# A change to a kernel

A Trainium2 kernel in raw Bass. Each change is traced through the code before it is run; then its result is given, and at the end why.

## The inputs

From the reference program:

~~~python
kernel_name = 'mk_seq_postln_d2_jaxref_r4_633cd6'
~~~

The reference program's inputs, by name, type and shape:

~~~text
L0_attn_x: float32 [4, 1024, 256]
L0_attn_A: float32 [16]
L0_attn_W_b: float32 [16, 256]
L0_attn_b_b: float32 [16]
L0_attn_W_c: float32 [256, 16]
L0_attn_b_c: float32 [256]
L0_attn_D: float32 [256]
L0_attn_W_t: float32 [1, 256]
L0_attn_b_t: float32 [1]
L0_attn_W_o: float32 [256, 256]
L0_attn_b_o: float32 [256]
L0_ffn_Wg: float32 [256, 8]
L0_ffn_W1: float32 [8, 256, 512]
L0_ffn_b1: float32 [8, 512]
L0_ffn_W2: float32 [8, 512, 256]
L0_ffn_b2: float32 [8, 256]
L1_attn_ln_w: float32 [256]
L1_attn_ln_b: float32 [256]
L1_attn_W_qkv: float32 [256, 768]
L1_attn_b_qkv: float32 [768]
L1_attn_W_proj: float32 [256, 256]
L1_attn_b_proj: float32 [256]
L1_ffn_w_gate: float32 [704, 256]
L1_ffn_w_up: float32 [704, 256]
L1_ffn_w_down: float32 [256, 704]
~~~

## The kernel

This version passes the check below. Parts that the changes do not touch are left out, as marked.

~~~python
from contextlib import ExitStack
import numpy as np
import concourse.bass as bass
from concourse import mybir
F32 = mybir.dt.float32
F32R = mybir.dt.float32r
U32 = mybir.dt.uint32
ALU = mybir.AluOpType
ACT = mybir.ActivationFunctionType
AX = mybir.AxisListType
P = 128
B, S, D = 4, 1024, 256
N = 16
TT = S // P
DC = D // P
HALF = 512
NH = S // HALF
E, HID = 8, 512
HC = HID // P
HEADS, DH = 16, 16
NP = HEADS // 2
NB = 4
CH = P // DH
KT = S // P
STACK = 3 * DH
MROWS = STACK + 2
ROW = 64
LEAD, START = 12, 6
EARLY = 2
SOON, LATER = 1, 4
I = 704
IH = I // 2
BLK = 16
IC = (I + P - 1) // P
WP = 88
WT = I // WP
LN_EPS = 1e-5
STEP = float(2 ** 22 + 16)
BIG = 3.0e38
ST = 256
SA = ST // P
TILES = 2 * B * S // ST + E - 1
T2 = 2 * TT
NG = B * TT // T2
DW = D + E
COLS = TILES * SA
I32 = mybir.dt.int32
class Flow:
    def __init__(self, sem, per):
        self.sem, self.per, self.seen = sem, per, 0
    def inc(self, ins, times=1, by=1):
        ins.then_inc(self.sem, by)
        self.seen += times * by
    def wait(self, eng, b, n, ahead=0):
        eng.wait_ge(self.sem, b * self.per + (ahead * self.per + n))
class Count:
    def __init__(self, sem):
        self.sem, self.seen = sem, 0
    def inc(self, ins, by=1):
        ins.then_inc(self.sem, by)
        self.seen += by
    def wait(self, eng, n):
        eng.wait_ge(self.sem, n)
def transformer(nc, xT, state_cols, WtT, WbT, Wc4, WoT, Dv, bo, sel, Wg, W1, b1, W2, b2, rev,
                lnw_d, lnb_d, Wqkv, bqkv_d, Wproj, bproj, w_gate, w_up, w_down, ident_d, out):
    ctx = ExitStack()
    with ctx:
        def sb(name, shape, dt=F32):
            return ctx.enter_context(nc.sbuf_tensor(name, shape, dt))
        def sem(name):
            return ctx.enter_context(nc.semaphore(name))
        ident = sb("ident", [P, P])
        Gm = sb("Gm", [P, DC, DW])
        Hz = sb("Hz", [P, B, DW])
# ... lines 75 to 86 left out
        X = sb("X", [P, TT, D])
        XT = sb("XT", [P, DC, S])
# ... lines 89 to 139 left out
        tmp1 = sb("tmp1", [P, TILES, HC])
        Qs = sb("Qs", [P, NB, S], F32R)
        Ks = sb("Ks", [P, NB, S], F32R)
        Qh = sb("Qh", [P, DC, S], F32R)
        Kh = sb("Kh", [P, DC, S], F32R)
        Ql1 = sb("Ql1", [P, S], F32R)
        Kl1 = sb("Kl1", [P, S], F32R)
        V = sb("V", [P, KT, HEADS, 32])
        Pb = sb("Pb", [P, 2, 4, HALF])
        OT = sb("OT", [P, 4, S])
        MX = sb("MX", [P, 2, 2, TT, 2])
        NM = sb("NM", [P, 2, TT])
        NMs = sb("NMs", [P, 2, 2, TT], F32R)
        MR = sb("MR", [4 * TT, 2, P], F32R)
# ... lines 154 to 179 left out
        GT = XT[:, 0, 0:HALF].rearrange("p (c o n) -> p c o n", c=DC, o=DC)
        HmT = XT[:, 1, 0:D].rearrange("p (o n) -> p o n", o=DC)
        Hm = XT[:, 1, D:2 * D]
        XN = Vf[:, 2 * S:4 * S].rearrange("p (t d) -> p t d", t=TT)
        Xin = XT[:, :, :].rearrange("p c s -> p (c s)").rearrange("p (t d) -> p t d", t=TT)
        Y1, Y2 = (v.rearrange("p (t d) -> p t d", t=TT) for v in (Qhf, Khf))
        R, ZN = Y1, Y2
        OP = OTf.rearrange("p (u n) -> p u n", u=NP)
        Ql = [OT[:, 3, :], Ql1[:, :]]
        Kl = [OT[:, 2, :], Kl1[:, :]]
        ON = [Pb[:, k, 0, 0:D] for k in range(2)]
        MT = XT
        XQ = Pf[0]
        OB = XQ.rearrange("p (t d) -> p t d", t=TT)
        XW = Pf[1][:, TT * D // 2:]
        SGb, Hb, qn_h, qm_h, HQ = (OTf[:, k * I:(k + 1) * I] for k in range(5))
        HT = Pf[1][:, 0:IC * P].rearrange("p (c n) -> p c n", c=IC)
        XM = [XW[:, 2 * D:4 * D], OTf[:, 5 * I:5 * I + 2 * D]]
# ... lines 198 to 200 left out
        PS = ctx.enter_context(nc.psum_tensor("PS", [P, 8, HALF], F32))
        def h_dram(name, shape):
            return nc.dram_tensor(name, shape, F32, kind="Internal").ap()
# ... lines 204 to 218 left out
        UN = 2 * TT * 2
        SLOTS = NP * UN + NP
        STK, KST = 16 * 12, 16 * 3
        flows = dict(
            **{f"gat{g}": 16 * 4 for g in range(4)}, xin=16, cp=1, svc=1, y1=TT, y2=TT,
            ve=1, rs=2, nm=1, vel=2, rsl=4, nml=2, zn=TT, xn=1, xw=TT, xa=TT - 2 + TT // 2, xd=2 + TT // 2, x2=1, vm=1, trp=4 + 2, xt=4 + 2, xl=TT - 3,
            qkp=8, qka=8, qkv=8, vp=TT, vv=TT, **{f"stk{k}": NP // NB * STK - (0 if k else KST) for k in range(NB)}, kst=KST, mrow=16 * 2 * NP,
            slp=SLOTS, sld=SLOTS, nms=NP,
            bp=2 * KT * NP, ex=2 * KT * NP, pv=KT * NP, ov=NP,
# ... lines 228 to 231 left out
        F = {k: Flow(sem("f_" + k), v) for k, v in flows.items()}
        CHAIN, AHEAD = 132, 13
        F["ahead"].per = AHEAD
        F["chain"].per = CHAIN
        C = {k: Count(sem("c_" + k)) for k in (
# ... lines 237 to 240 left out
        def hold(eng, name):
            eng.sem_inc(spare[name], 1)
        def unit_slot(n):
            return n + (1 + max(0, n - UN - LATER) // UN if n >= UN + SOON else 0)
        def turn_slot(p):
            if p + 1 == NP:
                return SLOTS - 1
            return UN * (p + 1) + (LATER if p else SOON) + p
        def slot_bank(i):
            return (4, 5, 6, 0, 1, 2)[i % 6] if i < UN else 4 + (i - UN) % 3
        def value_bank(t):
            return (4, 7)[t] if t < EARLY else (3, 7)[t % 2]
        def slot_free(i):
            before = [k for k in range(max(0, i - 8), i) if slot_bank(k) == slot_bank(i)]
            return before[-1] + 1 if before else 0
# ... lines 256 to 264 left out
        WN = [Khf[0:WP, :].rearrange("p (t k) -> p t k", t=WT),
# ... lines 266 to 277 left out
        N_CONST, N_LATE = 16 * 10, 16 * 8
        N_TURNS = (4, 8, len(turns))
        w_tile = [12 + n for n in range(4)] + [22 + n for n in range(4)] + [32 + n for n in range(6)]
        @block.sync
        def _(sp):
            def load(dst, src, done=s_const):
                sp.dma_start(dst, src).then_inc(done, 16)
# ... lines 285 to 291 left out
            load(sel_sb[:, :], sel)
            load(ident[:, :], ident_d)
            load(wg_sb[:, :, :], Wg.rearrange("(c p) n -> p c n", p=P))
            for b in range(B):
# ... lines 296 to 304 left out
            def load_ffn(w, src):
                sp.dma_start(WN[w], src.rearrange("(t p) k -> p t k", p=WP if w < 2 else P)).then_inc(s_wld[w], 16)
# ... lines 307 to 310 left out
            def load_w1(k):
                e = sp.value_load(tab[0:1, k:k + 1], min_val=0, max_val=E - 1)
                if k >= 2:
                    sp.wait_ge(C["hp"].sem, HC * (k - 1))
                C["w1a" if k % 2 == 0 else "w1b"].inc(sp.dma_start(
                    W1t[k % 2], W1[bass.ds(e, 1), :, :].rearrange("o (c p) n -> p (o c) n", p=P)), by=16)
                return e
            def load_w2(k, e):
                if k >= 2:
                    sp.wait_ge(C["yp"].sem, SA * (k - 1))
                if k == 0:
                    sp.wait_ge(C["ix"].sem, 2)
                C["w2a" if k % 2 == 0 else "w2b"].inc(sp.dma_start(
                    W2t[k % 2], W2[bass.ds(e, 1), :, :].rearrange("o (c p) n -> p (o c) n", p=P)), by=16)
                if k >= 2:
                    sp.wait_ge(C["ye"].sem, k - 1)
                C["b2a" if k % 2 == 0 else "b2b"].inc(sp.dma_start(
                    b2t[k % 2], b2[bass.ds(e, 1), :].to_broadcast([P, D])), by=16)
            def store_y(k):
                sp.wait_ge(C["ye"].sem, k + 1)
                C["sta" if k % 2 == 0 else "stb"].inc(sp.dma_start(
                    y_slot[k * ST:(k + 1) * ST, :].rearrange("(a p) d -> p a d", p=P), Ym[k % 2]), by=16)
# ... lines 333 to 348 left out
            for k in range(NB):
                for a in range(2):
                    sp.dma_start(Ks[ROW * a + STACK:ROW * a + MROWS, k, :].bitcast(F32), ones[:, :]).then_inc(s_one, 16)
            with sp.Fori(0, B) as b:
                def stack(p):
# ... lines 354 to 356 left out
                    if p >= NB:
                        F["bp"].wait(sp, b, 2 * KT * (p - NB + 1))
                    for dst, high, parts in ((Qs, Qh, (0, 1, 0)), (Ks, Kh, (0, 0, 1))):
                        low = Ql if dst is Qs else Kl
                        if p == 0:
                            F["qkv"].wait(sp, b, 2 if dst is Qs else 4)
                        for a in range(1 if p == 0 and dst is Ks else 2):
                            h = 2 * p + a
                            c, r = h // CH, (h % CH) * DH
                            hi, lo = high[r:r + DH, c, :].bitcast(F32), low[c][r:r + DH, :].bitcast(F32)
                            for row, part in enumerate(parts):
                                at = ROW * a + row * DH
                                F[f"stk{k}"].inc(sp.dma_start(dst[at:at + DH, k, :].bitcast(F32), lo if part else hi), by=16)
                def maxima_row(p):
                    F["sld"].wait(sp, b, turn_slot(p) + 1)
                    if p >= NB:
                        F["bp"].wait(sp, b, 2 * KT * (p - NB + 1))
                    hold(sp, "sp")
                    for a in range(2):
                        r, at = ROW * a + STACK, 2 * a * TT
                        F["mrow"].inc(sp.dma_start(
                            Qs[r:r + 2, p % NB, :].rearrange("o (t q) -> o t q", t=TT).bitcast(F32),
                            MR[at:at + 2 * TT, p % 2, :].bitcast(F32)), by=16)
                for p in range(NB):
# ... lines 381 to 388 left out
        def _(pool):
# ... lines 390 to 408 left out
            pool.wait_ge(C["py"].sem, 1)
            def fetch(b):
                F["xin"].inc(pool.dma_start(
                    Xin, x_mid.rearrange("(n p) d -> p n d", p=P)[:, bass.ds(b * TT, TT), :]), by=16)
                F["cp"].inc(pool.tensor_copy(posb[:, :, :], posy[:, bass.ds(b, 1), :, :].rearrange("p o k t -> p (o k) t")))
                F["svc"].inc(pool.tensor_copy(svb[:, :, :], sv[:, bass.ds(b, 1), :, :].rearrange("p o k t -> p (o k) t")))
            def gathers(groups):
                for g in groups:
                    for t in (2 * g, 2 * g + 1):
                        for k, dst in enumerate((Y1, Y2)):
                            F[f"gat{g}"].inc(pool.indirect_dma_start(
                                dst[:, t, :], None, y_slot[:, :], bass.IndirectOffsetOnAxis(posb[:, k, t:t + 1], 0)), by=16)
            def residual(b, ahead):
                F["xw"].wait(pool, b, TT, ahead)
                hold(pool, "pool")
                F["xn"].inc(pool.tensor_copy(X[:, :, :], XN))
            def first_keys(b, ahead):
                F["qkv"].wait(pool, b, 4, ahead)
                hold(pool, "pool")
                for row, part in enumerate((Kh[DH:2 * DH, 0, :].bitcast(F32), Kh[DH:2 * DH, 0, :].bitcast(F32), Kl[0][DH:2 * DH, :].bitcast(F32))):
                    at = ROW + row * DH
                    F["kst"].inc(pool.dma_start(Ks[at:at + DH, 0, :].bitcast(F32), part), by=16)
            def value_ones(b, ahead):
                F["xn"].wait(pool, b, 1, ahead)
                hold(pool, "pool")
                F["vm"].inc(pool.memset(V[:, :, :, DH:32], 1.0))
            def sequence(b, more):
                if more:
                    F["vv"].wait(pool, b, TT)
                    F[f"stk{NB - 1}"].wait(pool, b, NP // NB * STK)
                    hold(pool, "pool")
# ... lines 440 to 484 left out
            with pool.Fori(0, B - 1) as b:
                sequence(b, True)
            sequence(B - 1, False)
            pool.wait_ge(s_one, 1 + 16 * 2 * NB)
        @block.scalar
        def _(act):
            act.preload_act_table_set("natural_log_exp_and_others")
            act.wait_ge(s_const, N_CONST)
            act.wait_ge(C["gt"].sem, 1)
            C["gte"].inc(act.activation(XT[:, 0, 0:HALF], PS[:, 4, :], ACT.Copy))
            act.wait_ge(s_proT, 1)
            C["hm"].inc(act.activation(Hm, PS[:, 7, 0:D], ACT.Copy))
# ... lines 497 to 529 left out
            def x_turned(k):
                act.wait_ge(C["tp"].sem, k + 1)
                if k >= 2:
                    act.wait_ge(C["hp"].sem, HC * (k - 1))
                C["te"].inc(act.activation(XTm[k % 2], PS[:, 0, :].rearrange("p (c n) -> p c n", c=DC), ACT.Copy))
# ... lines 535 to 550 left out
            def ahead_root(b, ahead):
                F["ve"].wait(act, b, 1, ahead)
                F["rs"].inc(act.activation(lnv[:, :, :], ve[:, :, :], ACT.Ln))
                F["rs"].wait(act, b, 1, ahead)
                F["rs"].inc(act.activation(y0[:, :, :], lnv[:, :, :], ACT.Exp, scale=-0.5))
            def next_rows(b, ahead, rows):
                F["nm"].wait(act, b, 1, ahead)
                hold(act, "act")
                for t in rows:
                    F["zn"].inc(act.activation(ZN[:, t, :], R[:, t, :], ACT.Identity, scale=rstd[:, 1, t:t + 1], bias=nmr[:, 1, t:t + 1]))
            def next_residual(rows):
                for t in rows:
                    F["xw"].inc(act.activation(XN[:, t, :], R[:, t, :], ACT.Identity, scale=rstd[:, 0, t:t + 1], bias=nmr[:, 0, t:t + 1]))
            def turned(b, ahead):
                for u in range(4):
                    c, th = u // 2, u % 2
                    F["trp"].wait(act, b, u + 1, ahead)
                    F["xt"].inc(act.activation(XT[:, c, th * HALF:(th + 1) * HALF], PS[:, u, :], ACT.Identity,
                                               scale=lnw[:, c:c + 1], bias=lnb[:, c:c + 1]))
            def qk_evac(b, ahead, units):
                for u in units:
                    F["qkp"].wait(act, b, u + 1, ahead)
                    c, w, th = u // 4, (u % 4) // 2, u % 2
                    dst = (Kh if w else Qh)[:, c, th * HALF:(th + 1) * HALF]
                    F["qka"].inc(act.activation(dst, PS[:, u % 4, :], ACT.Identity,
                                                bias=bqkv[:, w * DC + c:w * DC + c + 1]))
            def sequence(b, more):
                def evac_o(p):
                    F["pv"].wait(act, b, KT * (p + 1))
                    F["ov"].inc(act.activation(OP[:, p, :], PS[:, 7, :], ACT.Copy))
                def late_root(i):
                    F["vel"].wait(act, b, i + 1)
                    F["rsl"].inc(act.activation(ll[:, :], vl[:, :], ACT.Ln))
                    F["rsl"].wait(act, b, 2 * i + 1)
                    F["rsl"].inc(act.activation(yl[:, :], ll[:, :], ACT.Exp, scale=-0.5))
                def late_rows(i, rows):
                    F["nml"].wait(act, b, i + 1)
                    hold(act, "act")
                    for t in rows:
                        F["xa"].inc(act.activation((OB if i else X)[:, t, :], R2[:, t, :], ACT.Identity, scale=rl[:, t:t + 1], bias=nl[:, t:t + 1]))
                qk_evac(b, 0, range(3, 8))
                for t in range(TT):
                    F["vp"].wait(act, b, t + 1)
                    if t == TT // 2:
                        F["xn"].wait(act, b, 1)
                        hold(act, "act")
                    F["vv"].inc(act.activation(V[:, t, :, 0:DH], PS[:, value_bank(t), 0:D].rearrange("p (h d) -> p h d", d=DH),
                                               ACT.Copy))
                for p in range(NP):
# ... lines 600 to 629 left out
                def silu(t):
                    F["gup"].wait(act, b, t + 1)
                    if t:
                        F["hh"].wait(act, b, t)
                    F["sg"].inc(act.activation(SGb.rearrange("p (a n) -> p a n", a=2), PS[:, 0:2, 0:IH], ACT.Silu))
# ... lines 635 to 674 left out
            with act.Fori(0, B - 1) as b:
                sequence(b, True)
            sequence(B - 1, False)
        @block.tensor
        def _(pe):
            pe.wait_ge(s_const, N_CONST)
            for b in range(B):
                for c in range(DC):
                    pe.matmul(PS[32 * b:32 * b + 32, 7, 0:D], wc_sb[:, c, :], wo_sb[:, c, :], start=(c == 0), stop=False)
                ins = pe.matmul(PS[32 * b:32 * b + 32, 7, 0:D], sel_sb[:, :], bo_sb[:, :], start=False, stop=True)
            ins.then_inc(s_proT, 1)
            pe.wait_ge(s_pro, 6)
            for c in range(DC):
                for o in range(DC):
                    ins = pe.transpose(PS[:, 4, (c * DC + o) * P:(c * DC + o + 1) * P], Gm[:, c, o * P:(o + 1) * P], ident[:, :])
            C["gt"].inc(ins)
            for c in range(DC):
# ... lines 692 to 694 left out
            for m, w in enumerate((wt_sb, wb_sb)):
                for h in range(NH):
                    for c in range(DC):
                        for b in range(B):
                            ins = pe.matmul(PS[32 * b:32 * b + 32, 2 * m + h, :], w[:, c, :],
                                            xTb[b][:, c, h * HALF:(h + 1) * HALF], start=(c == 0), stop=(c == DC - 1),
                                            skip_group_check=True)
            ins.then_inc(s_proT, 1)
            pe.wait_ge(C["hm"].sem, 1)
            for o in range(DC):
                ins = pe.transpose(PS[:, 6, o * P:(o + 1) * P], Hm[:, o * P:(o + 1) * P], ident[:, :])
            C["ht"].inc(ins)
            pe.wait_ge(C["gte"].sem, 1)
            pe.wait_ge(C["wgc"].sem, 1)
            for c in range(DC):
                for o in range(DC):
                    ins = pe.matmul(PS[:, 5, (c + 1) * E:(c + 2) * E], GT[:, c, o, :], wgc[:, o, :], start=(o == 0), stop=(o == DC - 1))
            C["gw"].inc(ins)
            pe.wait_ge(C["hte"].sem, 1)
            pe.wait_ge(C["gw"].sem, 2)
            for o in range(DC):
                ins = pe.matmul(PS[:, 5, 4 * E:5 * E], HmT[:, o, :], wgc[:, o, :], start=(o == 0), stop=(o == DC - 1))
            C["hw"].inc(ins)
            pe.wait_ge(C["hw"].sem, 2)
            pe.wait_ge(s_scan, 2)
            def state_out(h):
                b = h // 2
                if h >= 2:
                    pe.wait_ge(C["lc"].sem, h - 1)
                for q in range(4):
                    if h >= 2:
                        pe.wait_ge(C["xn"].sem, 4 * (h - 2) + q + 1)
                    t = 4 * (h % 2) + q
                    o = PS[:, t, 0:DW]
                    for c in range(DC):
                        pe.matmul(o, xTb[b][:, c, t * P:(t + 1) * P], Gm[:, c, :], start=(c == 0), stop=False)
                    C["l0"].inc(pe.matmul(o, hh_sb[:, t * P:(t + 1) * P], Hz[:, b, :], start=False, stop=True))
            def warm(n, bank):
                for _ in range(n):
                    ins = pe.matmul(PS[:, bank, :], ident[:, :], wqkv[:, 0, 0:HALF], start=True, stop=True)
            def ranks(g):
                h = 4 + 2 * g
                pe.wait_ge(C["mk"].sem, g + 1)
                pe.wait_ge(C["xn"].sem, 4 * h + 2)
                pe.wait_ge(C["lc"].sem, h + 1)
                m2 = M2[:, :, :].rearrange("p e t -> p (e t)")
                pe.matmul(PS[:, 0, DW:DW + E * T2], below[:, :], m2, start=True, stop=True)
                C["rk"].inc(pe.matmul(PS[:, 1, DW:DW + E * T2], ones_sq[:, :], m2, start=True, stop=True))
            pe.wait_ge(s_late, N_LATE)
            for h in range(2 * B):
                if h == 6:
                    ranks(0)
                    pe.wait_ge(C["rd"].sem, 1)
                state_out(h)
            ranks(1)
            warm(14, 2)
            pe.wait_ge(C["lh"].sem, 1)
            for b in range(B):
                pe.wait_ge(C["ah"].sem, b + 1)
                for n in range(2 * TT):
                    ins = pe.matmul(PS[:, 3, 0:COLS], lowhot[b][:, n, :], highhot[b][:, n, :],
                                    start=(b == 0 and n == 0), stop=(b == B - 1 and n == 2 * TT - 1))
            C["ix"].inc(ins)
            def x_turn(k):
                pe.wait_ge(C[("xa", "xb", "xc")[k % 3]].sem, 16 * SA * (k // 3 + 1))
                if k:
                    pe.wait_ge(C["te"].sem, k)
                for c in range(DC):
                    for a in range(SA):
                        ins = pe.transpose(PS[:, 0, c * ST + a * P:c * ST + (a + 1) * P], Xm[k % 3][:, a, c * P:(c + 1) * P], ident[:, :])
                C["tp"].inc(ins)
            def first_layer(k):
                pe.wait_ge(C["te"].sem, k + 1)
                pe.wait_ge(C["w1a" if k % 2 == 0 else "w1b"].sem, 16 * (k // 2 + 1))
                for hc in range(HC):
                    if k >= 2:
                        pe.wait_ge(C["hr"].sem, HC * (k - 2) + hc // 2 * 2 + 2)
                    for c in range(DC):
                        ins = pe.matmul(PS[:, 2 + 2 * (k % 2) + hc // 2, hc % 2 * ST:(hc % 2 + 1) * ST],
                                        W1t[k % 2][:, c, hc * P:(hc + 1) * P], XTm[k % 2][:, c, :],
                                        start=(c == 0), stop=(c == DC - 1))
                    C["hp"].inc(ins)
            def second_layer(k):
                pe.wait_ge(C["hr"].sem, HC * (k + 1))
                pe.wait_ge(C["w2a" if k % 2 == 0 else "w2b"].sem, 16 * (k // 2 + 1))
                if k >= 2:
                    pe.wait_ge(C["ye"].sem, k - 1)
                for a in range(SA):
                    for hc in range(HC):
                        ins = pe.matmul(PS[:, 6 + k % 2, a * D:(a + 1) * D], HTm[k % 2][:, hc, a * P:(a + 1) * P],
                                        W2t[k % 2][:, hc, :], start=(hc == 0), stop=(hc == HC - 1))
                    C["yp"].inc(ins)
            x_turn(0)
            for k in range(TILES):
                first_layer(k)
                if k + 1 < TILES:
                    x_turn(k + 1)
                if k:
                    second_layer(k - 1)
                if k in w_tile:
                    n = w_tile.index(k)
                    pe.wait_ge(s_wqn, 1 + sum(n >= m for m in N_TURNS))
                    if n:
                        pe.wait_ge(s_wev, n)
                    for p0, p1, at, src, w in turns[n][0]:
                        ins = pe.transpose(PS[p0:p1, 1, at:at + w], src, ident[0:w, 0:w])
                    ins.then_inc(s_wtr, 1)
            second_layer(TILES - 1)
            pe.wait_ge(s_one, 1 + 16 * 2 * NB)
            with pe.Fori(0, B) as b:
                def turn(src, base, wait):
                    for u in range(4):
                        c, th = u // 2, u % 2
                        for q in range(4):
                            t = 4 * th + q
                            if c == 0 and wait is not None:
                                F["zn"].wait(pe, b, wait + t + 1)
                            ins = pe.transpose(PS[:, u, q * P:(q + 1) * P], src[:, t, c * P:(c + 1) * P], ident[:, :])
                        F["trp"].inc(ins)
                turn(ZN, 0, 0)
                F["xt"].wait(pe, b, 4)
                for u in range(8):
                    c, w, th = u // 4, (u % 4) // 2, u % 2
                    if u >= 4:
                        F["qkv"].wait(pe, b, u - 3)
                    for kc in range(DC):
                        if w:
                            tokens = XT[:, kc, th * HALF:(th + 1) * HALF].rearrange("p (i q) -> p i q", q=P)
                        else:
                            tokens = XT[:, kc, :].rearrange("p (i h q) -> p h i q", h=2, q=P)[:, th, :, :]
                        ins = pe.matmul(PS[:, u % 4, :].rearrange("p (i q) -> p i q", q=P),
                                        wqkv[:, kc, w * D + c * P:w * D + (c + 1) * P], tokens,
                                        start=(kc == 0), stop=(kc == DC - 1))
                    F["qkp"].inc(ins)
                def values(t):
                    same = [k for k in range(t) if value_bank(k) == value_bank(t)]
                    if same:
                        F["vv"].wait(pe, b, same[-1] + 1)
                    if t == EARLY:
                        F["qkv"].wait(pe, b, 8)
                    for kc in range(DC):
                        ins = pe.matmul(PS[:, value_bank(t), 0:D], XT[:, kc, t * P:(t + 1) * P], wqkv[:, kc, 2 * D:3 * D],
                                        start=(kc == 0), stop=(kc == DC - 1))
                    F["vp"].inc(ins)
                def score_max(n):
                    p, r = n // UN, n % UN
                    t, kh, a = r // 4, r % 4 // 2, r % 2
                    if r == 0:
                        F[f"stk{p % NB}"].wait(pe, b, (p // NB + 1) * STK - (0 if p % NB else KST))
                    if n == 0:
                        F["kst"].wait(pe, b, KST)
                    i = unit_slot(n)
                    if slot_free(i):
                        F["sld"].wait(pe, b, slot_free(i))
                    rows = slice(ROW * a, ROW * a + STACK)
                    F["slp"].inc(pe.matmul(PS[:, slot_bank(i), :], Qs[rows, p % NB, t * P:(t + 1) * P],
                                           Ks[rows, p % NB, kh * HALF:(kh + 1) * HALF], start=True, stop=True))
                def turn_max(p):
                    i = turn_slot(p)
                    F["nms"].wait(pe, b, p + 1)
                    F["sld"].wait(pe, b, slot_free(i))
                    F["slp"].inc(pe.transpose(PS[0:4 * TT, slot_bank(i), 0:P],
                                              NMs[:, :, :, :].rearrange("p a k t -> p (a k t)").bitcast(F32), ident[:, :]))
                issued = [0]
                def maxima(upto):
                    while issued[0] < min(upto, NP * UN):
                        n = issued[0]
                        if n == UN + SOON:
                            turn_max(0)
                        if n >= 2 * UN + LATER and n % UN == LATER:
                            turn_max(n // UN - 1)
                        score_max(n)
                        issued[0] += 1
                def transposed_scores(p, kt, qh):
                    n = 2 * (KT * p + kt) + qh
                    if n >= 2:
                        F["ex"].wait(pe, b, n - 1)
                    for a in range(2):
                        rows = slice(ROW * a, ROW * a + MROWS)
                        ins = pe.matmul(PS[:, 2 * qh + a, :], Ks[rows, p % NB, kt * P:(kt + 1) * P],
                                        Qs[rows, p % NB, qh * HALF:(qh + 1) * HALF], start=True, stop=True)
                    F["bp"].inc(ins)
                def weigh(m):
                    p, kt = m // KT, m % KT
                    if kt == 0 and p:
                        F["ov"].wait(pe, b, p)
                    F["ex"].wait(pe, b, 2 * m + 2)
                    for qh in range(2):
                        for a in range(2):
                            j = 2 * a + qh
                            ins = pe.matmul(PS[32 * j:32 * j + 32, 7, :], V[:, kt, 2 * p + a, :], Pb[:, kt % 2, 2 * qh + a, :],
                                            start=(kt == 0), stop=(kt == KT - 1), skip_group_check=True)
                    F["pv"].inc(ins)
                def keep_warm(n):
                    for _ in range(n):
                        pe.matmul(PS[:, 3, 0:P], ident[:, :], ident[:, :], start=True, stop=True)
                for t in range(EARLY):
                    values(t)
                F["vv"].wait(pe, b, 1)
                maxima(3)
                F["qkv"].wait(pe, b, 8)
                for t in range(EARLY, TT):
                    maxima(5 * (t - EARLY + 1))
                    values(t)
                F["vv"].wait(pe, b, TT)
                F["vm"].wait(pe, b, 1)
                maxima(UN)
                keep_warm(8)
                maxima(UN + SOON)
                keep_warm(3)
                for n in range(SOON, START):
                    maxima(UN + n + 1)
                    keep_warm(1)
                LAST = (NP * UN - UN - LEAD) // 4
                for m in range(NP * KT):
                    p, kt = m // KT, m % KT
                    if kt == 0:
                        F["mrow"].wait(pe, b, 16 * 2 * (p + 1))
                    ahead = UN + min(LEAD + 4 * m, START + 5 * m)
                    step = UN + min(LEAD + 4 * (m + 1), START + 5 * (m + 1)) - ahead
                    transposed_scores(p, kt, 0)
                    maxima(ahead + 2)
                    transposed_scores(p, kt, 1)
                    if m == LAST:
                        turn_max(NP - 1)
                    maxima(ahead + 3)
                    if m:
                        weigh(m - 1)
                    maxima(ahead + step)
                weigh(NP * KT - 1)
                F["ov"].wait(pe, b, NP)
                def heads_turn(i):
                    if i >= 2:
                        F["on"].wait(pe, b, 2 * i - 2)
                    for p in range(NP):
                        ins = pe.transpose(PS[:, 2 * (i % 2) + p // 4, p % 4 * P:(p % 4 + 1) * P],
                                           OP[:, p, i * P:(i + 1) * P], ident[:, :])
                    F["op"].inc(ins)
                def project(n):
                    F["mt"].wait(pe, b, n + 1)
                    if n >= 2:
                        F["rr"].wait(pe, b, n - 1)
                    o = PS[:, 6 + n % 2, 0:D]
                    for c in range(DC):
                        ins = pe.matmul(o, MT[:, c, n * P:(n + 1) * P], wproj[:, c, :], start=(c == 0), stop=(c == DC - 1))
                    F["pr"].inc(ins)
                heads_turn(0)
                for n in range(TT):
                    if n % 2 == 0 and n + 2 < TT:
                        heads_turn(n // 2 + 1)
                    F["on"].wait(pe, b, n + 1)
                    if n >= 2:
                        F["mt"].wait(pe, b, n - 1)
                    for c in range(DC):
                        ins = pe.transpose(PS[:, 4 + n % 2, c * P:(c + 1) * P], ON[n % 2][:, c * P:(c + 1) * P], ident[:, :])
                    F["mp"].inc(ins)
                    if n:
                        project(n - 1)
                project(TT - 1)
                XQv = XQ.rearrange("p (t d) -> p t d", t=TT)
                def x_tile_turn(t, bank, at):
                    if t < 4:
                        F["xq"].wait(pe, b, t // 2 + 1)
                    else:
                        F["xp"].wait(pe, b, t // 2 - 1)
                    for c in range(DC):
                        ins = pe.transpose(PS[:, bank, at + c * P:at + (c + 1) * P], XQv[:, t, c * P:(c + 1) * P], ident[:, :])
                    return ins
                def gate_up(t):
                    if t:
                        F["hh"].wait(pe, b, t)
                    if t >= 3:
                        F["xl"].wait(pe, b, t - 2)
                    else:
                        F["xt"].wait(pe, b, 4 + t // 2 + 1)
                    for w, wT in enumerate((wgT, wuT)):
                        for a in range(2):
                            for c in range(DC):
                                ins = pe.matmul(PS[:, 2 * w + a, 0:IH], XT[:, c, t * P:(t + 1) * P],
                                                wT[:, c, a * IH:(a + 1) * IH], start=(c == 0), stop=(c == DC - 1))
                    F["gup"].inc(ins)
                def down(t):
                    F["htv"].wait(pe, b, t + 1)
                    if t >= 2:
                        F["dr"].wait(pe, b, t - 1)
                    for c in range(IC):
                        k = min(P, I - c * P)
                        ins = pe.matmul(PS[:, 6 + t % 2, 0:D], HT[0:k, c, :], wdT[0:k, c, :],
                                        start=(c == 0), stop=(c == IC - 1))
                    F["dp"].inc(ins)
                x_tile_turn(0, 4, 0)
                F["trp"].inc(x_tile_turn(1, 4, D))
                gate_up(0)
                F["trp"].inc(x_tile_turn(2, 5, 0))
                for t in range(TT):
                    if t + 1 < TT:
                        gate_up(t + 1)
                    if t:
                        down(t - 1)
                    F["hq"].wait(pe, b, t + 1)
                    if t == 0:
                        F["xt"].wait(pe, b, 4 + 2)
                    elif t + 2 < TT:
                        F["xl"].wait(pe, b, t)
                    for c in range(IC):
                        k = min(P, I - c * P)
                        ins = pe.transpose(PS[0:k, 4 + c // 4, (c % 4) * P:(c % 4 + 1) * P], HQ[:, c * P:c * P + k], ident[:, :])
                    if t + 3 < TT:
                        ins = x_tile_turn(t + 3, 5, D)
                    F["htp"].inc(ins)
                down(TT - 1)
        @block.vector
        def _(dve):
            cnt = [0]
            def pro(ins):
                cnt[0] += 1
                ins.then_inc(s_pro, 1)
                dve.wait_ge(s_pro, cnt[0])
            dve.wait_ge(s_const, N_CONST)
            pro(dve.memset(ones_sq[:, :], 1.0))
            pro(dve.tensor_scalar(cols[:, 6:7], cols[:, 1:2], -1.0, None, ALU.mult))
            for c in range(DC):
                pro(dve.tensor_scalar(Gm[:, c, 0:D], wo_sb[:, c, :], cols[:, 4 + c:5 + c], None, ALU.mult))
                pro(dve.tensor_tensor(Gm[:, c, c * P:(c + 1) * P], Gm[:, c, c * P:(c + 1) * P], ident[:, :], ALU.add))
            pro(dve.memset(Hz[:, :, :], 0.0))
            dve.wait_ge(C["hm"].sem, 1)
            for b in range(B):
                ins = dve.tensor_copy(Hz[32 * b:32 * b + 32, b, 0:D], Hm[32 * b:32 * b + 32, :])
            pro(ins)
            dve.wait_ge(C["wgs"].sem, 1)
            for c in range(DC):
                ins = dve.scalar_tensor_tensor(wgc[:, c, :], PS[:, 5, 0:E], -1.0 / D, wg_sb[:, c, :], ALU.mult, ALU.add)
            C["wgc"].inc(ins)
            dve.wait_ge(s_proA, 1)
            pro(dve.tensor_scalar(aa[:, :], aa[:, :], 1.0, None, ALU.add))
            pro(dve.reciprocal(aa[:, :], aa[:, :]))
            pro(dve.tensor_scalar(aa[:, :], aa[:, :], 0.99, 0.01, ALU.mult, ALU.add))
            dve.sem_inc(s_scan, 1)
            pro(dve.tensor_tensor_scan(below[:, :], ones_sq[:, :], ident[:, :], 0.0, ALU.mult, ALU.add))
            pro(dve.tensor_tensor(below[:, :], below[:, :], ident[:, :], ALU.subtract))
            pro(dve.tensor_scalar(below[:, :], below[:, :], -1.0, None, ALU.add))
            pro(dve.tensor_tensor_scan(lane[:, :], ones_sq[:, :], ones_sq[:, :], -1.0, ALU.mult, ALU.add))
            pro(dve.tensor_scalar(bounds[:, :], lane[:, 0:S * B // ST], float(ST), None, ALU.mult))
            pro(dve.tensor_reduce(token[:, 0:1], below[:, :], AX.X, ALU.add))
            pro(dve.tensor_scalar(token[:, 0:1], token[:, 0:1], -1.0, -1.0, ALU.mult, ALU.add))
            pro(dve.tensor_scalar(token[:, 1:B * TT], lane[:, 1:B * TT], float(P), token[:, 0:1], ALU.mult, ALU.add))
            pro(dve.memset(keep[:, :], 1.0))
            pro(dve.memset(keep[:, :].rearrange("p (e t) -> p e t", t=T2)[:, :, 0], 0.0))
            pro(dve.memset(count[:, :], 0.0))
            dve.wait_ge(s_proA, 3)
            pro(dve.tensor_tensor_scan(hh_sb, aa[:, :], bu[:, :], cols[:, 3:4], ALU.mult, ALU.add))
            dve.sem_inc(s_scan, 1)
            def norm(h):
                for q in range(4):
                    dve.wait_ge(C["l0"].sem, 4 * h + q + 1)
                    ins = dve.bn_stats(st[:, q, :], PS[:, 4 * (h % 2) + q, 0:D])
                pro(ins)
                for q in range(4):
                    ins = dve.bn_aggr(mv[:, q, :], st[:, q, :])
                pro(ins)
                C["ve"].inc(dve.tensor_scalar(ve[:, 0, 0:4], mv[:, 0:4, 1], LN_EPS, None, ALU.add))
                C["lc"].inc(dve.tensor_copy(rt[:, 0, 4 * (h % 4):4 * (h % 4) + 4, :], PS[:, 4 * (h % 2):4 * (h % 2) + 4, D:DW]))
                dve.wait_ge(C["rs"].sem, 2 * h + 2)
                r = rsA[:, 4 * (h % 4):4 * (h % 4) + 4]
                pro(dve.tensor_tensor(yt[:, 0, 0:4], y0[:, 0, 0:4], y0[:, 0, 0:4], ALU.mult))
                pro(dve.tensor_tensor(yt[:, 0, 0:4], yt[:, 0, 0:4], ve[:, 0, 0:4], ALU.mult))
                pro(dve.tensor_scalar(yt[:, 0, 0:4], yt[:, 0, 0:4], -0.5, 1.5, ALU.mult, ALU.add))
                pro(dve.tensor_tensor(r, yt[:, 0, 0:4], y0[:, 0, 0:4], ALU.mult))
                C["nm"].inc(dve.scalar_tensor_tensor(nmA[:, 4 * (h % 4):4 * (h % 4) + 4], mv[:, 0:4, 0], -1.0, r, ALU.mult, ALU.mult))
            a = lambda k: rt[:, k, :, :]
            one = lambda k: r1[:, k, :]
            bc = lambda k: r1[:, k, :].unsqueeze(2).to_broadcast([P, T2, E])
            rv = rev_sb[:, 0, :].unsqueeze(1).to_broadcast([P, T2, E])
            et = lambda v: v[:, :].rearrange("p (e t) -> p e t", t=T2)
            def choose(g):
                dve.wait_ge(C["lc"].sem, 4 * (g + 1))
                for k in range(2):
                    L = a(0) if k == 0 else a(3)
                    pro(dve.tensor_reduce(one(k), L, AX.X, ALU.max))
                    pro(dve.tensor_tensor(a(1), L, bc(k), ALU.is_equal))
                    pro(dve.tensor_tensor(a(1), a(1), rv, ALU.mult))
                    pro(dve.tensor_reduce(one(2 + k), a(1), AX.X, ALU.max))
                    pro(dve.tensor_tensor(a(4 + k), a(1), bc(2 + k), ALU.is_equal))
                    if k == 0:
                        pro(dve.tensor_scalar(a(2), a(4), -BIG, None, ALU.mult))
                        pro(dve.tensor_tensor(a(3), a(0), a(2), ALU.add))
                C["mk"].inc(dve.tensor_tensor(M2[:, :, :].rearrange("p e t -> p t e"), a(4), a(5), ALU.add))
                pro(dve.tensor_tensor(one(4), one(1), one(0), ALU.subtract))
                C["df"].inc(dve.tensor_tensor(one(4), one(4), rsA[:, :], ALU.mult))
            def place(g):
                dve.wait_ge(C["rk"].sem, g + 1)
                pro(dve.tensor_tensor_scan(run[:, :], keep[:, :], PS[:, 1, DW:DW + E * T2], 0.0, ALU.mult, ALU.add))
                C["rd"].inc(dve.tensor_tensor(rank[:, :], PS[:, 0, DW:DW + E * T2], run[:, :], ALU.add))
                dve.wait_ge(C["rd"].sem, g + 1)
                pro(dve.tensor_tensor(et(rank), et(rank), count[:, :].unsqueeze(2).to_broadcast([P, E, T2]), ALU.add))
                pro(dve.tensor_tensor(count[:, :], count[:, :], et(run)[:, :, T2 - 1], ALU.add))
                for k in range(2):
                    pro(dve.tensor_tensor(pick[:, k, :, :], et(rank).rearrange("p e t -> p t e"), a(4 + k), ALU.mult))
                bb = slice(2 * g, 2 * g + 2)
                for k in range(2):
                    pro(dve.tensor_copy(which[:, bb, k, :], one(2 + k).rearrange("p (b t) -> p b t", t=TT)))
                    pro(dve.tensor_reduce(posr[:, bb, k, :], pick[:, k, :, :].rearrange("p (b t) e -> p b t e", t=TT), AX.X, ALU.add))
                pro(dve.tensor_copy(lowi[:, bb, :, :], posr[:, bb, :, :]))
                pro(dve.tensor_scalar(lowi[:, bb, :, :], lowi[:, bb, :, :], P - 1, None, ALU.bitwise_and))
                pro(dve.tensor_copy(low[:, bb, :, :], lowi[:, bb, :, :]))
                if g == 0:
                    dve.sem_inc(C["lw"].sem, 1)
                    C["lw"].seen += 1
            def weights(g):
                dve.wait_ge(C["ee"].sem, g + 1)
                bb = slice(2 * g, 2 * g + 2)
                w = lambda k: one(k).rearrange("p (b t) -> p b t", t=TT)
                pro(dve.tensor_scalar(one(6), one(5), 1.0, None, ALU.add))
                pro(dve.reciprocal(sv[:, bb, 0, :], w(6)))
                pro(dve.tensor_tensor(sv[:, bb, 1, :], w(5), sv[:, bb, 0, :], ALU.mult))
            def low_hot(b):
                for k in range(2):
                    for t in range(TT):
                        ins = dve.tensor_scalar(lowhot[b][:, k * TT + t, :], lane[:, :], low[:, b, k, t:t + 1],
                                                token[:, b * TT + t:b * TT + t + 1], ALU.is_equal, ALU.mult)
                pro(ins)
            def high_hot(b):
                n = 2 * TT
                if b >= 2:
                    C[f"mid{b % 2}"].wait(dve, 16 * B // 2)
                C["ah"].inc(dve.tensor_tensor(highhot[b], lane[:, 0:COLS].unsqueeze(1).to_broadcast([P, n, COLS]),
                                              high[:, b, :, :].rearrange("p k t -> p (k t)").unsqueeze(2).to_broadcast([P, n, COLS]),
                                              ALU.is_equal))
            for h in range(4):
                norm(h)
                if h == 0:
                    dve.wait_ge(s_late, N_LATE)
            choose(0)
            norm(4)
            place(0)
            norm(5)
            norm(6)
            norm(7)
            weights(0)
            choose(1)
            place(1)
            ke = lambda v: v.unsqueeze(1).to_broadcast([P, TILES, E])
            kk = lane[:, 0:TILES].unsqueeze(2).to_broadcast([P, TILES, E])
            NB16 = S * B // ST
            pro(dve.tensor_tensor(full[:, :, :], count[:, :].unsqueeze(2).to_broadcast([P, E, NB16]),
# ... lines 1140 to 1154 left out
            dve.sem_inc(C["py"].sem, 1)
# ... lines 1156 to 1179 left out
            def quant(src, parts, n, dst, xn, m):
                nb = n // BLK
                v3 = lambda t: t.rearrange("p (k w) -> p k w", w=BLK)
                bc = lambda t: t[0:parts, 0:nb].unsqueeze(2).to_broadcast([parts, nb, BLK])
                yield dve.tensor_reduce(qmx[0:parts, 0:nb], v3(src), AX.X, ALU.max, apply_absolute_value=True)
                yield dve.tensor_scalar(qsc[0:parts, 0:nb], qmx[0:parts, 0:nb], 1.0 / 6.0, 1e-12, ALU.mult, ALU.max)
                yield dve.tensor_scalar(qmx[0:parts, 0:nb], qsc[0:parts, 0:nb], 1.0 + 2.0 ** -22, None, ALU.mult)
# ... lines 1187 to 1193 left out
            def weight_quant():
                for w in range(3):
                    dve.wait_ge(s_wld[w], 16)
                    parts, n = (WP, WT * D) if w < 2 else (P, DC * I)
                    flat = WN[w].rearrange("p t k -> p (t k)")
                    for h in range(2):
                        sl = flat[:, h * n // 2:(h + 1) * n // 2]
                        for ins in quant(sl, parts, n // 2, sl, WQ1[0:parts, 0:n // 2], WQ2[0:parts, 0:n // 2]):
                            pro(ins)
                            yield
                    dve.sem_inc(s_wqn, 1)
# ... lines 1205 to 1216 left out
            def row_statistics(src, rows, link):
                for t in rows:
                    ins = dve.bn_stats(st[:, t, :], src[:, t, :])
                link(ins)
                hold(dve, "dve")
                for t in rows:
                    ins = dve.bn_aggr(mv[:, t, :], st[:, t, :])
                link(ins)
# ... lines 1225 to 1237 left out
            def linked(b, flow, count, ahead=0):
                def link(ins):
                    count[0] += 1
                    F[flow].inc(ins)
                    F[flow].wait(dve, b, count[0], ahead)
                return link
            def ahead_variance(link):
                link(dve.tensor_scalar(ve[:, 1, :], mv[:, :, 1], 1.0 + LN_EPS, LN_EPS * LN_EPS, ALU.mult, ALU.add))
                F["ve"].inc(dve.tensor_scalar(ve[:, 0, :], mv[:, :, 1], LN_EPS, None, ALU.add))
            def ahead_norm(b, ahead, link):
                F["rs"].wait(dve, b, 2, ahead)
                link(dve.tensor_tensor(yt[:, :, :], y0[:, :, :], y0[:, :, :], ALU.mult))
                link(dve.tensor_tensor(yt[:, :, :], yt[:, :, :], ve[:, :, :], ALU.mult))
                link(dve.tensor_scalar(yt[:, :, :], yt[:, :, :], -0.5, 1.5, ALU.mult, ALU.add))
                link(dve.tensor_tensor(rstd[:, :, :], yt[:, :, :], y0[:, :, :], ALU.mult))
                F["nm"].inc(dve.scalar_tensor_tensor(nmr[:, :, :], mv[:, :, 0].unsqueeze(1).to_broadcast([P, 2, TT]), -1.0,
                                                     rstd[:, :, :], ALU.mult, ALU.mult))
            def qk_low(b, ahead, units):
                for u in units:
                    c, w, th = u // 4, (u % 4) // 2, u % 2
                    F["qka"].wait(dve, b, u + 1, ahead)
                    hi, lo = ((Kh, Kl) if w else (Qh, Ql))
                    sl = slice(th * HALF, (th + 1) * HALF)
                    F["qkv"].inc(dve.scalar_tensor_tensor(lo[c][:, sl], PS[:, u % 4, :], bqkv[:, w * DC + c:w * DC + c + 1],
                                                          hi[:, c, sl].bitcast(F32), ALU.add, ALU.subtract))
                    F["qkv"].wait(dve, b, u + 1, ahead)
            def sequence(b, more):
# ... lines 1265 to 1268 left out
                def late_statistics(flow, t):
                    F[flow].wait(dve, b, t + 1)
                    hold(dve, "dve")
                    return dve.bn_stats(stl[:, t, :], R2[:, t, :])
# ... lines 1273 to 1291 left out
                def row_maxima(lo, hi):
                    for n in range(lo, hi):
                        p, r = n // UN, n % UN
                        t, kh, a = r // 4, r % 4 // 2, r % 2
                        i = unit_slot(n)
                        F["slp"].wait(dve, b, i + 1)
                        F["sld"].inc(dve.tensor_reduce(MX[:, p % 2, a, t, kh:kh + 1], PS[:, slot_bank(i), :], AX.X, ALU.max))
                def negated_maxima(p):
                    F["sld"].wait(dve, b, unit_slot(UN * (p + 1) - 1) + 1)
                    link(dve.tensor_reduce(NM[:, :, :], MX[:, p % 2, :, :, :], AX.X, ALU.max, negate=True))
                    link(dve.tensor_copy(NMs[:, :, 0, :], NM[:, :, :]))
                    F["nms"].inc(dve.tensor_tensor(NMs[:, :, 1, :], NM[:, :, :], NMs[:, :, 0, :].bitcast(F32), ALU.subtract))
                def maxima_rows(p):
                    i = turn_slot(p)
                    F["slp"].wait(dve, b, i + 1)
                    if p >= 2:
                        F["mrow"].wait(dve, b, 16 * 2 * (p - 1))
                    F["sld"].inc(dve.tensor_copy(MR[:, p % 2, :], PS[0:4 * TT, slot_bank(i), 0:P]))
                row_maxima(0, UN)
                for p in range(NP):
                    negated_maxima(p)
                    gap = LATER if p else SOON
                    if p + 1 < NP:
                        row_maxima(UN * (p + 1), UN * (p + 1) + gap)
                    maxima_rows(p)
                    if p + 1 < NP:
                        row_maxima(UN * (p + 1) + gap, UN * (p + 2))
                F["xn"].wait(dve, b, 1)
                hold(dve, "dve")
# ... lines 1321 to 1327 left out
                def proj_add(n):
                    F["pr"].wait(dve, b, n + 1)
                    if n == 0:
                        F["x2"].wait(dve, b, 1)
                    F["rr"].inc(dve.tensor_tensor(R2[:, n, :], PS[:, 6 + n % 2, 0:D], X[:, n, :], ALU.add))
                def ffn_add(t):
                    F["dp"].wait(dve, b, t + 1)
                    F["dr"].inc(dve.tensor_tensor(R2[:, t, :], PS[:, 6 + t % 2, 0:D], X[:, t, :], ALU.add))
# ... lines 1336 to 1344 left out
                    F["on"].inc(dve.tensor_tensor(ON[n % 2].rearrange("p (h d) -> p h d", d=DH), heads[:, :, qh, 0:DH],
                                                  rc[:, qh, :].unsqueeze(2).to_broadcast([P, HEADS, DH]), ALU.mult))
# ... lines 1347 to 1357 left out
                def quant_x(g):
                    if g:
                        F["xa"].wait(dve, b, 2 * g)
                        F["xq"].wait(dve, b, g)
                    else:
                        F["xd"].wait(dve, b, 2)
                    sl_g = slice(g * w, (g + 1) * w)
                    for q, ins in enumerate(quant(Xf[:, sl_g], P, w, XQ[:, sl_g], XW[:, 0:w], XQ[:, sl_g])):
                        if q < 9:
                            link(ins)
                        else:
                            F["xq"].inc(ins)
                def scales_x(g):
                    F["xa"].wait(dve, b, 2 * g)
                    nb = w // BLK
                    sl_b = slice(g * nb, (g + 1) * nb)
                    link(dve.tensor_reduce(qmx[:, sl_b], Xf[:, g * w:(g + 1) * w].rearrange("p (k w) -> p k w", w=BLK), AX.X, ALU.max,
                                           apply_absolute_value=True))
                    link(dve.tensor_scalar(qsc[:, sl_b], qmx[:, sl_b], 1.0 / 6.0, 1e-12, ALU.mult, ALU.max))
                    link(dve.tensor_scalar(qmx[:, sl_b], qsc[:, sl_b], 1.0 + 2.0 ** -22, None, ALU.mult))
                    F["xr"].inc(dve.reciprocal(qin[:, sl_b], qmx[:, sl_b]))
# ... lines 1379 to 1419 left out
            with dve.Fori(0, B - 1) as b:
                sequence(b, True)
            sequence(B - 1, False)
        assert all(f.seen in (f.per, 2 * f.per) for f in F.values())
def kernel(L0_attn_x, L0_attn_A, L0_attn_W_b, L0_attn_b_b, L0_attn_W_c, L0_attn_b_c, L0_attn_D, L0_attn_W_t,
# ... lines 1425 to 1432 left out
    pad = lambda a: np.tile(np.concatenate([np.broadcast_to(f(a), (N,)), zeros(N)]), B)
    first = np.tile(np.concatenate([zeros(N), np.ones(N, np.float32)]), B)
    arrays = dict(
# ... lines 1436 to 1449 left out
        rev=np.tile(np.arange(E, 0, -1, dtype=np.float32), (P, TT)),
# ... lines 1451 to 1463 left out
    handles = {k: nc.dram_tensor(k, v.shape, F32, kind="ExternalInput").ap() for k, v in arrays.items()}
    out = nc.dram_tensor("out", (B * S, D), F32, kind="ExternalOutput").ap()
# ... lines 1466 to 1469 left out
~~~

## The check

Each version is built for the chip and then run in the instruction-level simulator with its race detector on. The run must end, and the outputs must be finite and agree with the reference within bounds. A version can fail by a data race, a semaphore race, a deadlock, NaN or inf, wrong values, a read of memory that it has not written, or a refusal by the build. The simulator fills memory that was never written with NaN and refuses most reads of bytes that still belong to an earlier tile.

## Change 1, to the kernel above

~~~diff
--- before.py
+++ after.py
@@ -887,24 +887,30 @@
                     F["pv"].inc(ins)
                 def keep_warm(n):
                     for _ in range(n):
-                        pe.matmul(PS[:, 3, 0:P], ident[:, :], ident[:, :], start=True, stop=True)
+                        pe.matmul(PS[:, 3, :], Qs[0:STACK, 0, 0:P], Ks[0:STACK, 0, 0:HALF], start=True, stop=True)
                 for t in range(EARLY):
                     values(t)
                 F["vv"].wait(pe, b, 1)
                 maxima(3)
                 F["qkv"].wait(pe, b, 8)
                 for t in range(EARLY, TT):
-                    maxima(5 * (t - EARLY + 1))
+                    n = 5 * (t - EARLY)
+                    maxima(n + 3)
+                    if t > EARLY:
+                        F["vv"].wait(pe, b, (t - 1) // 2 * 2 + 1)
+                        keep_warm(1)
+                    maxima(n + 5)
                     values(t)
+                F["vv"].wait(pe, b, TT - 1)
+                maxima(UN)
+                keep_warm(9)
+                maxima(UN + SOON)
+                keep_warm(4)
+                for n in range(SOON, START):
+                    maxima(UN + n + 1)
+                    keep_warm(1 + n % 2)
                 F["vv"].wait(pe, b, TT)
                 F["vm"].wait(pe, b, 1)
-                maxima(UN)
-                keep_warm(8)
-                maxima(UN + SOON)
-                keep_warm(3)
-                for n in range(SOON, START):
-                    maxima(UN + n + 1)
-                    keep_warm(1)
                 LAST = (NP * UN - UN - LEAD) // 4
                 for m in range(NP * KT):
                     p, kt = m // KT, m % KT
@@ -951,6 +957,8 @@
                     if n:
                         project(n - 1)
                 project(TT - 1)
+                for _ in range(32):
+                    pe.matmul(PS[:, 3, 0:P], ident[:, :], ident[:, :], start=True, stop=True)
                 XQv = XQ.rearrange("p (t d) -> p t d", t=TT)
                 def x_tile_turn(t, bank, at):
                     if t < 4:
~~~

### Trace

1. The hunks.
   - `keep_warm`: writes all 512 columns of PSUM bank 3 instead of 128. It reads `Qs[0:48, 0, 0:128]` and `Ks[0:48, 0, 0:512]`, not `ident`.
   - Value loop: `maxima` is split at n+3 and n+5. For t>2 a wait on `vv` and one `keep_warm` come between.
   - After the loop: a wait `vv` ≥ TT-1. The waits on `vv` TT and on `vm` move below the prefix of score maxima. The warm counts become 9, 4 and 1+n%2.
   - After `project(TT - 1)`: 32 matmuls of `ident` into bank 3, columns 0:128.
   - No semaphore gains an increment.

2. Operands of `keep_warm`. `Qs` and `Ks` are F32R, and `score_max` with a=0 has the same form: `rows = slice(ROW * a, ROW * a + STACK)`, so 0:48, 128 stationary columns and 512 moving. The output is 128 partitions by 512 fp32, which is 2048 bytes, exactly one bank. The Trainium skill page on PSUM allows one bank per matmul. The form is legal.

3. Are rows 0:48 of slot 0 written before the first `keep_warm`? The call `maxima(3)` precedes every one of them, and `score_max(0)` executes `F[f"stk{p % NB}"].wait(...)` for 192-48 = 144. `stack(0)` issues 6 DMAs for `Qs` and 3 for `Ks`, and 9·16 = 144, so the full count covers all of them. The missing three for a=1 of `Ks` are counted by `kst` and touch rows 64 up, which `keep_warm` does not read. The bytes are present for every batch.

4. Can slot 0 be rewritten under a warm read? `stack(4)` waits `F["bp"].wait(sp, b, 2 * KT * (p - NB + 1))`, which is 16: all transposed scores of pair 0. Every `keep_warm` stands before the m loop on PE, and the TensorE page says matmuls start and complete in program order. `bp` 16 therefore follows the last warm read. `maxima_row(0)` writes rows 48:50 and 112:114, outside rows 0:48, so it may overlap in time harmlessly. Lines 354 to 356 are left out, but the later transposed scores read the same rows, so the next batch's refill must already lie beyond them.

5. Bank 3 in the value loop. `value_bank` gives t=0:4, 1:7, 2:3, 3:7, 4:3, 5:7, 6:3, 7:7. The new wait `(t - 1) // 2 * 2 + 1` gives:
   - t=3: 3, so value 2 has been copied out of bank 3.
   - t=4: 3, and value 3 lies in bank 7.
   - t=5: 5, so value 4 is copied.
   - t=6: 5.
   - t=7: 7, so value 6 is copied.

   Among the values, 2, 4 and 6 are exactly the users of bank 3. An increment attached to the ACT `activation` fires at its completion, so no ACT read of bank 3 is open at any of the five warms. The earlier DVE read of bank 3, for unit 7 in `qk_low`, is closed by `F["qkv"].wait(pe, b, 8)`.

6. Could a warm destroy value data? At t=4 it runs before `values(4)`, and at t=6 before `values(6)`. Both start with `start=(kc == 0)` and overwrite. At t=3, 5 and 7 the bank holds an already copied value. No accumulation group is open in bank 3 at those points.

7. Could the earlier `vv` waits deadlock? At t=3 the need is `vp` 3, already issued. At t=5 the need is `vv` 5; ACT's trip t=4 waits `vp` 5 and `F["xn"].wait(act, b, 1)`. PE has issued `values(4)`. The old code met the same dependency at `values(6)`, after `vp` 6 and 25 units; now it is met after `vp` 5 and 18 units. `xn` comes from pool's `residual`, which waits `xw` ≥ TT, made after the first batch by ACT's `next_residual`. The placement inside pool's `sequence` is left out, but the printed pool waits near it (`qkv` 4, `xw`) name no score unit between 19 and 25 and no `vp` 6. At t=7, `vv` 7 needs `vp` 7, issued at t=6. After the loop `vv` 7 is already met. No cycle appears.

8. Does splitting `maxima` alter slots? Old trip t reached 5(t-1), and the new n+5 = 5(t-2)+5 is the same. For t=2 the first call `maxima(3)` issues nothing, t=3 reaches 8 then 10, t=7 reaches 28 then 30. The order of `slp` is unchanged, and `maxima` has its own local n, so the outer name n disturbs nothing.

9. The moved waits. `maxima(32)`, unit 32 and the units up to START now run before `vv` 8. Their banks are 4, 5, 6, 0, 1, 2 for slots below 32 and 4, 5, 6 afterwards. Value 7 is in bank 7, value 0's bank 4 was released by `F["vv"].wait(pe, b, 1)`, and banks 0 to 2 by `qkv` 8. Nothing in that stretch reads `V`. The first reader, `weigh(0)`, runs at m=1, after both moved waits, and it is also the first writer of bank 7. `turn_max(0)` at n=33 has its own waits on `nms` and `sld` and needs neither `vv` nor `vm`.

10. Is an ordering that flowed from `vv` 8 through `slp` lost to another engine? DVE's `row_maxima` touches `MX` and the slot banks; `maxima_rows` touches `MR`. Pool waits on `vv` TT itself before it reuses the tokens' buffer. ACT's exponentials follow its own evacuations in its queue and need `bp`, still after both waits. The printed consumers keep their cover.

11. Warm loop after the value loop: SOON=1 to 5, counts 2,1,2,1,2. Bank 3 is next written by `transposed_scores(0, 0, 1)` with a=1, on rows 64:114, a different row tile. The PSUM page warns that different row tiles must not write one bank at once. Does that occur? `transposed_scores(0, 0, 0)` comes between, and its a=0 half uses rows 0:50, in the same row tile as the warm; then comes qh=1, a=0 on those rows into bank 2 before the a=1 write. The warm writes lie several same-tile matmuls earlier. Inside the loop the next bank-3 write is `values`, over all 128 rows. The concern is small but rests on queue order.

12. The 32 tail matmuls. Bank 3 was last written by `heads_turn(3)`, banks 2 and 3, read by DVE for n=6 and 7. PE executed `F["on"].wait(pe, b, n + 1)` with n=7, so 8, before the transposes and thus before these matmuls. The `on` increment is on the multiply out of `heads`, after the reciprocal it uses. Projections are in banks 6 and 7, and the `mp` transposes in 4 and 5. `gate_up(0)` then overwrites bank 3 with `start=True` on the same engine, and no reader waits on a warm result. `ident` is constant. This closes.

13. Forecast: no printed line yields a fault. The riskiest access is the full-bank warm write to bank 3 between values, closed by the wait whose sequence is 3, 3, 5, 5, 7. The remaining doubt is the left-out part of pool's `sequence` around `xn`, and the row-tile change of step 11. The version is expected to pass.

Verdict before the run: it passes the check (chance of passing: 88 in 100).

### Result

The version failed with a data race.

~~~text
PsumBankConflict: PSUM bank conflict (core 0): PE WRITE(PS) and the earlier PE WRITE(PS) both use PSUM bank 3, partitions 0-31, and nothing orders them: the earlier instruction is PE instruction #1173 and engine PE is only synchronized with PE instructions through #1169. PSUM collision: two Tensor Engine matmuls from different row tiles (stationary operands at SBUF partitions 0 and 64, tiling mode 64x128) write the same PSUM bank quadrant (partitions 0-127 and 0-127) without ordering. The PE array runs different row tiles of one tiling mode concurrently; on trn2 this is NRT error 1004 (PSUM_COLLISION) at 4 or more fp32 columns per matmul and silently wrong sums at 1-2 columns.
Prior Instruction I-5898 :  PE Matmult out=[dt.float32@PS_set+1536:[[4096, 128], [1, 512]]] in=[dt.float32r@Ks_set:[[4096, 48], [1, 512]], dt.float32r@Qs_set:[[4096, 48], [1, 128]]] start_tensor_calc=True stop_tensor_calc=True tile_size=(64, 128) tile_position=(0, 0) 
Current Instruction I-5919 :  PE Matmult out=[dt.float32@PS_set+1536:[[4096, 128], [1, 512]]] in=[dt.float32r@Qs_set+262656:[[4096, 50], [1, 512]], dt.float32r@Ks_set+262144:[[4096, 50], [1, 128]]] start_tensor_calc=True stop_tensor_calc=True tile_size=(64, 128) tile_position=(64, 0)  update:S[f_bp]++1
~~~

## Trying a fix

Step 11 names this pair: prior I-5898 (#1173) is a `keep_warm` matmul at tile (0, 0), current I-5919 the a=1 half of `transposed_scores(0, 0, 1)` at (64, 0). PE is synchronized only through #1169, so queue order fails. The warm needs row tile 64.

~~~diff
--- before.py
+++ after.py
@@ -888,5 +888,5 @@
                 def keep_warm(n):
                     for _ in range(n):
-                        pe.matmul(PS[:, 3, :], Qs[0:STACK, 0, 0:P], Ks[0:STACK, 0, 0:HALF], start=True, stop=True)
+                        pe.matmul(PS[:, 3, :], Qs[ROW:ROW + STACK, 0, 0:P], Ks[ROW:ROW + STACK, 0, 0:HALF], start=True, stop=True)
                 for t in range(EARLY):
                     values(t)
~~~

Rows 64:112 put every warm in the row tile of the only scores that write bank 3, so queue order suffices. `score_max(0)` waits for `stk0` 144 and `kst` 48, which fill these rows in `Qs` and `Ks`, and `stack(4)` waits for `bp` 16. `values` uses all 128 rows, another tiling mode. Waits and counts stay the same. The remaining risk is a fault in the moved waits or the tail matmuls that the first stop hid. Chance of passing: 88 in 100.

The patched version passed the check.

The run confirms that the build and race check accept these warms, though not on a chip. The patch cures the row-tile conflict, adds no wait, and gives up no part of the change. "The warm needs row tile 64" is too strong: a semaphore wait proving the warms complete would also order the write. "Every warm" holds for `keep_warm` only, since the 32 tail matmuls read all 128 rows of `ident`.

## Why change 1 failed

The PSUM page and the message give the rule: two row tiles of one tiling mode must not write one bank quadrant unordered, and queue order is not enough. Before the change, `keep_warm` read all 128 rows of `ident`, outside the 64-row mode.

The PSUM page measures error 1004 for an overlap. Whether a chip would reach it here is unclear, since five matmuls stand between the two writes.

The trace in hindsight. Step 11 reached the place and let it go. It cited the page's warning for this very write, then closed on "several same-tile matmuls earlier" and called the concern "small but rests on queue order". Of the five matmuls that stand between the last warm and the a=1 write, three read rows from 0, but two, the a=1 half of `transposed_scores(0, 0, 0)` and unit 39, already read rows from 64, and none of the five proves the warm complete.

The printed waits would have shown the gap. Between the last warm and the a=1 write come waits on `vv` 8, `vm` 1, `mrow` 32, and `sld` up to 38. `mrow` 32 rests on `turn_slot(0)` = 33, so on `sld` 34; `sld` 38 stops at slot 37, which is unit 36. None of them proves that the two warms after unit 37 have completed.

Step 2 was right that the form is legal, but its model, `score_max`, never writes bank 3, so it says nothing about which row tiles meet there. The a=1 form of the same call, which the patched version uses, would have matched the next writer's row tile. Step 13 then ranked the full-bank warm between the values as the riskiest access and left the row-tile change as a remaining doubt, at 88.

To carry over. When a filler matmul reads fewer than all 128 rows, list by row tile the matmuls before and after it that write the same PSUM bank and quadrants. For each from another row tile of the same tiling mode, look for a semaphore wait or an explicit drain proving the earlier of the two complete, or move the filler to the same row tile; between different row tiles of one tiling mode PE queue order does not serve.
